# A change to a kernel

A Trainium2 kernel in Tile. Each change is traced through the code before it is run; then its result is given, and at the end why.

## The inputs

The reference program's inputs, by name, type and shape:

~~~text
x: float32 [1, 384, 384, 128]
L0_conv_norm_g: float32 [128]
L0_conv_norm_b: float32 [128]
L0_conv_Wl: float32 [128, 128]
L0_conv_bl: float32 [128]
L0_conv_Wlg: float32 [128, 128]
L0_conv_blg: float32 [128]
L0_conv_Wr: float32 [128, 128]
L0_conv_br: float32 [128]
L0_conv_Wrg: float32 [128, 128]
L0_conv_brg: float32 [128]
L0_conv_onorm_g: float32 [128]
L0_conv_onorm_b: float32 [128]
L0_conv_Wout: float32 [128, 128]
L0_conv_bout: float32 [128]
L0_conv_Wg: float32 [128, 128]
L0_conv_bg: float32 [128]
L1_conv_W_left: float32 [128, 128]
L1_conv_b_left: float32 [128]
L1_conv_W_right: float32 [128, 128]
L1_conv_b_right: float32 [128]
L1_conv_W_gate: float32 [128, 128]
L1_conv_b_gate: float32 [128]
L1_conv_W_eq: float32 [128, 128]
L1_conv_b_eq: float32 [128]
L1_conv_W_out: float32 [128, 128]
L1_conv_b_out: float32 [128]
L1_conv_ln_scale: float32 [128]
L1_conv_ln_bias: float32 [128]
~~~

## The kernel

This version passes the check below.

~~~python
from contextlib import ExitStack
import concourse.bass as bass
import concourse.tile as tile
from concourse import mybir
from concourse.masks import make_identity
from concourse._compat import with_exitstack
F32 = mybir.dt.float32
AF = mybir.ActivationFunctionType
ALU = mybir.AluOpType
PSUM = bass.MemoryType.PSUM
DRAM = bass.MemoryType.DRAM
P = 128
EPS = 1e-5
@with_exitstack
def triangle_then_gated_row_kernel(ctx: ExitStack, tc: tile.TileContext, a: dict, out: bass.AP):
    nc = tc.nc
    x = a["x"].rearrange("b i j c -> (b i) j c")
    y = out.rearrange("b i j c -> (b i) j c")
    N, _, C = x.shape
    H = a["L0_conv_Wl"].shape[1]
    assert C == P and H == P and N % P == 0
    NB = N // P
    G = 64
    NG = N // G
    XR = 16
    RG = 4
    cpool = ctx.enter_context(tc.tile_pool(name="const", bufs=1))
    dpool = ctx.enter_context(tc.tile_pool(name="scratch", bufs=1, space=DRAM))
    lr_d = dpool.tile([H, N, N, 2], F32, name="lr_d")
    core_d = dpool.tile([N, H, N], F32, name="core_d")
    def const(shape, name):
        return cpool.tile(shape, F32, tag=name, name=name)
    def load(dst, src):
        nc.sync.dma_start(out=dst, in_=src)
    def column(name):
        t = const([P, 1], "col_" + name)
        load(t, a[name].rearrange("(p o) -> p o", o=1))
        return t
    def matrix(name):
        t = const([P, P], "mat_" + name)
        load(t, a[name])
        return t
    ident = const([P, P], "ident")
    make_identity(nc, ident)
    avg = const([P, P], "avg")
    nc.vector.memset(avg, 1.0 / P)
    mhalf = const([P, XR], "mhalf")
    nc.vector.memset(mhalf, -0.5)
    wcat = const([P, 4 * H], "wcat")
    bcat = const([1, 4 * H], "bcat")
    for n, (w, b) in enumerate((("Wl", "bl"), ("Wr", "br"), ("Wlg", "blg"), ("Wrg", "brg"))):
        load(wcat[:, n * H:(n + 1) * H], a["L0_conv_" + w])
        load(bcat[:, n * H:(n + 1) * H], a["L0_conv_" + b].rearrange("(o h) -> o h", o=1))
    g0, b0 = column("L0_conv_norm_g"), column("L0_conv_norm_b")
    go, bo = column("L0_conv_onorm_g"), column("L0_conv_onorm_b")
    wout0, bout0 = matrix("L0_conv_Wout"), column("L0_conv_bout")
    wg0, bg0 = matrix("L0_conv_Wg"), column("L0_conv_bg")
    wleft, bleft = matrix("L1_conv_W_left"), column("L1_conv_b_left")
    weq, beq = matrix("L1_conv_W_eq"), column("L1_conv_b_eq")
    wright, bright = matrix("L1_conv_W_right"), column("L1_conv_b_right")
    wgate, bgate = matrix("L1_conv_W_gate"), column("L1_conv_b_gate")
    wout1, bout1 = matrix("L1_conv_W_out"), column("L1_conv_b_out")
    lns, lnb = const([P, C], "lns"), const([P, C], "lnb")
    load(lns, a["L1_conv_ln_scale"].partition_broadcast(P))
    load(lnb, a["L1_conv_ln_bias"].partition_broadcast(P))
    wz = const([P, 4 * H], "wz")
    wc = const([P, C], "wc")
    bz = const([P, 1], "bz")
    with tc.tile_pool(name="prep", bufs=1) as pp, tc.tile_pool(name="prep_ps", bufs=1, space=PSUM) as ps:
        d = pp.tile([P, 1], F32, name="d")
        nc.vector.tensor_sub(d, b0, g0)
        m1 = pp.tile([P, P], F32, name="m1")
        nc.vector.tensor_scalar(m1, avg, d, None, ALU.mult)
        p1 = ps.tile([P, 4 * H], F32, name="p1")
        nc.tensor.matmul(p1, lhsT=m1, rhs=wcat, start=True, stop=False)
        nc.tensor.matmul(p1, lhsT=avg[0:1, :], rhs=bcat, start=False, stop=True)
        nc.vector.scalar_tensor_tensor(wz, wcat, g0, p1, ALU.mult, ALU.add)
        m2 = pp.tile([P, P], F32, name="m2")
        nc.vector.tensor_scalar(m2, avg, go, -1.0, ALU.mult, ALU.mult)
        p2 = ps.tile([P, C], F32, name="p2")
        nc.tensor.matmul(p2, lhsT=m2, rhs=wout0, start=True, stop=True)
        nc.vector.scalar_tensor_tensor(wc, wout0, go, p2, ALU.mult, ALU.add)
        p3 = ps.tile([P, 1], F32, name="p3")
        nc.tensor.matmul(p3, lhsT=wout0, rhs=bo, start=True, stop=True)
        nc.vector.tensor_add(bz, p3, bout0)
        nc.vector.tensor_add(wleft, wleft, weq)
        nc.vector.tensor_add(bleft, bleft, beq)
        nc.vector.tensor_scalar(bright, bright, float(N), None, ALU.mult)
    with tc.tile_pool(name="p1x", bufs=3) as xp, tc.tile_pool(name="p1lr", bufs=2) as lrp, \
         tc.tile_pool(name="p1w", bufs=3) as wp, \
         tc.tile_pool(name="p1t", bufs=2, space=PSUM) as tps, \
         tc.tile_pool(name="p1p", bufs=3, space=PSUM) as pps:
        chunks = [(ig, kb, c) for ig in range(NG) for kb in range(NB) for c in range(G // XR)]
        NQ = XR // 4
        loaded, normed = {}, {}
        def load_chunk(n):
            if n < len(chunks):
                ig, kb, c = chunks[n]
                i0 = ig * G + c * XR
                xt = xp.tile([P, XR, C], F32, tag="xt", name="xt")
                load(xt, x[i0:i0 + XR, kb * P:(kb + 1) * P, :].rearrange("i k c -> k i c"))
                loaded[n] = xt
        lr = {}
        def stats(n, q):
            if q == 0:
                normed[n] = [wp.tile(s, F32, tag=t, name=t) for t, s in
                             (("st", [P, XR, 6]), ("mv", [P, XR, 2]), ("rs", [P, XR]))]
            st, mv, rs = normed[n]
            for r in range(4 * q, 4 * q + 4):
                nc.vector.bn_stats(st[:, r, :], loaded[n][:, r, :])
            for r in range(4 * q, 4 * q + 4):
                nc.vector.bn_aggr(mv[:, r, :], st[:, r, :])
            if q == NQ - 1:
                nc.gpsimd.tensor_scalar(rs, mv[:, :, 1], EPS, 1.0, ALU.add, ALU.mult)
                nc.gpsimd.tensor_tensor(rs, rs, mhalf[:, :XR], ALU.pow)
        def front(n, q):
            xt, (_, mv, rs) = loaded[n], normed[n]
            z = wp.tile([P, 4, C], F32, tag="z", name="z")
            pt = tps.tile([P, 4, P], F32, tag="pt", name="pt")
            for r in range(4):
                rr = 4 * q + r
                nc.vector.tensor_scalar(
                    z[:, r, :], xt[:, rr, :], mv[:, rr, 0:1], rs[:, rr:rr + 1], ALU.subtract, ALU.mult
                )
                nc.tensor.transpose(pt[:, r, :], z[:, r, :], ident)
            zt = wp.tile([P, 4, P], F32, tag="zt", name="zt")
            nc.scalar.activation(zt, pt, AF.Identity, bias=1.0)
            return zt
        def back(n, q, zt):
            ig, kb, c = chunks[n]
            if c == 0 and q == 0:
                lr[ig, kb] = lrp.tile([P, H, G, 2], F32, tag="lr", name="lr")
            t = lr[ig, kb]
            for h2 in range(2):
                pr = pps.tile([P, 2, 4 * H], F32, tag="pr", name="pr")
                for r in range(2):
                    nc.tensor.matmul(pr[:, r, :], lhsT=zt[:, 2 * h2 + r, :], rhs=wz, start=True, stop=True)
                sg = wp.tile([P, 2, 2 * H], F32, tag="sg", name="sg")
                nc.scalar.activation(sg, pr[:, :, 2 * H:], AF.Sigmoid)
                i0 = c * XR + 4 * q + 2 * h2
                nc.vector.tensor_tensor(
                    t[:, :, i0:i0 + 2, :].rearrange("k h i s -> k i s h"),
                    pr[:, :, :2 * H].rearrange("k i (s h) -> k i s h", s=2),
                    sg.rearrange("k i (s h) -> k i s h", s=2),
                    ALU.mult,
                )
            if c == G // XR - 1 and q == NQ - 1:
                nc.sync.dma_start(
                    out=lr_d[:, kb * P:(kb + 1) * P, ig * G:(ig + 1) * G, :].rearrange("h k i s -> k h (i s)"),
                    in_=lr.pop((ig, kb)).rearrange("k h i s -> k h (i s)"),
                )
        for n in range(3):
            load_chunk(n)
        steps = [(n, q) for n in range(len(chunks)) for q in range(NQ)]
        for k in range(NQ + 1):
            stats(*steps[k])
        zt = front(*steps[0])
        for k, (n, q) in enumerate(steps):
            ahead = front(*steps[k + 1]) if k + 1 < len(steps) else None
            back(n, q, zt)
            if k + NQ + 1 < len(steps):
                stats(*steps[k + NQ + 1])
            zt = ahead
            if q == NQ - 1:
                del loaded[n], normed[n]
                load_chunk(n + 3)
    with tc.tile_pool(name="p2in", bufs=4) as inp, tc.tile_pool(name="p2out", bufs=3) as op, \
         tc.tile_pool(name="p2ps", bufs=2, space=PSUM) as ps:
        loaded = {}
        def load_h(h):
            if h < H:
                t = inp.tile([P, NB, N, 2], F32, tag="lrh", name="lrh")
                load(t.rearrange("p b i s -> p b (i s)"), lr_d[h].rearrange("(b p) i s -> p b (i s)", p=P))
                loaded[h] = t
        for h in range(3):
            load_h(h)
        for h in range(H):
            load_h(h + 3)
            t = loaded.pop(h)
            pc = ps.tile([P, NB, 512], F32, tag="pc", name="pc")
            ct = op.tile([P, NB, N], F32, tag="ct", name="ct")
            for ib in range(NB):
                for kb in range(NB):
                    nc.tensor.matmul(
                        pc[:, ib, :N], lhsT=t[:, kb, ib * P:(ib + 1) * P, 0], rhs=t[:, kb, :, 1],
                        start=(kb == 0), stop=(kb == NB - 1),
                    )
                if ib % 2 == 0:
                    nc.vector.tensor_copy(ct[:, ib, :], pc[:, ib, :N])
                else:
                    nc.scalar.copy(ct[:, ib, :], pc[:, ib, :N])
            nc.sync.dma_start(out=core_d[:, h, :].rearrange("(b p) j -> p b j", p=P), in_=ct)
    with tc.tile_pool(name="p3in", bufs=3) as inp, tc.tile_pool(name="p3out", bufs=3) as op, \
         tc.tile_pool(name="p3w", bufs=3) as wp, tc.tile_pool(name="p3s", bufs=4) as sp, \
         tc.tile_pool(name="p3ps", bufs=4, space=PSUM) as ps, \
         tc.tile_pool(name="p3ps2", bufs=2, space=PSUM) as ps2:
        def bank(name):
            return ps.tile([P, 512], F32, tag="bank", name=name)
        def work(name):
            return wp.tile([P, N], F32, tag=name, name=name)
        cols = [slice(b * P, (b + 1) * P) for b in range(NB)]
        loaded, rows = {}, {}
        yts = {}
        def load_rows(i0):
            if i0 < N:
                xt = inp.tile([P, RG, NB, C], F32, tag="xt", name="xt")
                load(xt, x[i0:i0 + RG].rearrange("i (b p) c -> p i b c", p=P))
                ct = inp.tile([P, RG, N], F32, tag="ct", name="ct")
                load(ct, core_d[i0:i0 + RG].rearrange("i h j -> h i j"))
                loaded[i0] = xt, ct
        def block_stats(mv, src):
            st = sp.tile([P, NB, 6], F32, tag="st", name="st")
            for b in range(NB):
                nc.vector.bn_stats(st[:, b, :], src[:, cols[b]])
            for b in range(NB):
                nc.vector.bn_aggr(mv[:, b, :], st[:, b, :])
        def tick(t):
            r0, r1, r2, r3, r4 = (rows.get(t - d) for d in range(5))
            mv = sp.tile([P, 2, NB, 2], F32, tag="mv", name="mv")
            rs = sp.tile([P, 2, NB], F32, tag="rs", name="rs")
            if r1:
                pg = bank("pg")
                nc.tensor.matmul(pg[:, :N], lhsT=wg0, rhs=r1["xT"], start=True, stop=True)
                gT = work("gT")
                nc.scalar.activation(gT, pg[:, :N], AF.Sigmoid, bias=bg0)
            if r3:
                py = ps2.tile([P, 512], F32, tag="py", name="py")
                for s in cols:
                    nc.tensor.matmul(py[:, s], lhsT=r3["u"][:, s], rhs=r3["wo"], start=True, stop=False)
                    nc.tensor.matmul(
                        py[:, s], lhsT=r3["res"][:, s], rhs=ident, start=False, stop=True, is_transpose=True
                    )
                block_stats(mv[:, 1], py)
                r3.update(py=py, mv=mv, rs=rs)
            if r2:
                pl, pg2 = bank("pl"), bank("pg2")
                nc.tensor.matmul(pl[:, N:N + 1], lhsT=wright, rhs=r2["tot"], start=True, stop=True)
                nc.tensor.matmul(pg2[:, :N], lhsT=wgate, rhs=r2["x1T"], start=True, stop=True)
                nc.tensor.matmul(pl[:, :N], lhsT=wleft, rhs=r2["x1T"], start=True, stop=True)
                g2 = work("g2")
                nc.scalar.activation(g2, pg2[:, :N], AF.Sigmoid, bias=bgate)
                rsum = sp.tile([P, 1], F32, tag="rsum", name="rsum")
                nc.vector.tensor_add(rsum, pl[:, N:N + 1], bright)
                wo = wp.tile([P, C], F32, tag="wo", name="wo")
                nc.gpsimd.tensor_scalar(wo, wout1, rsum, 1.0, ALU.mult, ALU.mult)
                res = work("res")
                nc.vector.tensor_scalar(res, r2["x1T"], bout1, None, ALU.add)
                u = work("u")
                nc.vector.scalar_tensor_tensor(u, pl[:, :N], bleft, g2, ALU.add, ALU.mult)
                r2.update(u=u, wo=wo, res=res)
            if r0:
                pxt, pcn = bank("pxt"), bank("pcn")
                pr = ps2.tile([P, 512], F32, tag="pr", name="pr")
                for b, s in enumerate(cols):
                    nc.tensor.transpose(pcn[:, s], r0["c"][:, s], ident)
                for b, s in enumerate(cols):
                    nc.tensor.transpose(pxt[:, s], r0["x"][:, b, :], ident)
                for s in cols:
                    nc.tensor.matmul(pr[:, s], lhsT=r0["c"][:, s], rhs=wc, start=True, stop=True)
                xT = work("xT")
                sums = sp.tile([P, 2], F32, tag="sums", name="sums")
                nc.scalar.activation(xT, pxt[:, :N], AF.Identity, accum_out=sums[:, 0:1])
                block_stats(mv[:, 0], pcn)
                r0.update(xT=xT, sums=sums, pr=pr, rs0=rs)
            lo, hi = (0 if r0 else 1), (2 if r3 else 1)
            if lo < hi:
                nc.gpsimd.tensor_scalar(rs[:, lo:hi], mv[:, lo:hi, :, 1], EPS, 1.0, ALU.add, ALU.mult)
                nc.gpsimd.tensor_tensor(
                    rs[:, lo:hi], rs[:, lo:hi], mhalf[:, :(hi - lo) * NB].rearrange("p (a b) -> p a b", b=NB), ALU.pow
                )
            if r1:
                v = work("v")
                pvt = bank("pvt")
                for b, s in enumerate(cols):
                    nc.scalar.activation(v[:, s], r1["pr"][:, s], AF.Identity, scale=r1["rs0"][:, 0, b:b + 1])
                    nc.tensor.transpose(pvt[:, s], v[:, s], ident)
                gz, x1T = work("gz"), work("x1T")
                tot = sp.tile([P, 1], F32, tag="tot", name="tot")
                nc.vector.scalar_tensor_tensor(
                    gz, pvt[:, :N], bz, gT, ALU.add, ALU.mult, accum_out=r1["sums"][:, 1:2]
                )
                nc.vector.tensor_add(x1T, gz, r1["xT"])
                nc.vector.tensor_add(tot, r1["sums"][:, 0:1], r1["sums"][:, 1:2])
                r1.update(x1T=x1T, tot=tot)
            if r4:
                mv4, rs4, yt = r4["mv"][:, 1], r4["rs"][:, 1], r4["y"]
                nm = sp.tile([P, NB], F32, tag="nm", name="nm")
                nc.vector.scalar_tensor_tensor(nm, mv4[:, :, 0], -1.0, rs4, ALU.mult, ALU.mult)
                for b, s in enumerate(cols):
                    nc.scalar.activation(
                        yt[:, b, :], r4["py"][:, s], AF.Identity, bias=nm[:, b:b + 1], scale=rs4[:, b:b + 1]
                    )
                nc.gpsimd.tensor_tensor(yt, yt, lns.unsqueeze(1).to_broadcast([P, NB, C]), ALU.mult)
                nc.gpsimd.tensor_tensor(yt, yt, lnb.unsqueeze(1).to_broadcast([P, NB, C]), ALU.add)
        load_rows(0)
        load_rows(RG)
        for t in range(N + 4):
            if t < N:
                r = t % RG
                if r == 0:
                    load_rows(t + 2 * RG)
                    xt, ct = loaded.pop(t)
                    yt = op.tile([P, RG, NB, C], F32, tag="yt", name="yt")
                    yts[t] = yt
                rows[t] = {"x": xt[:, r], "c": ct[:, r], "y": yt[:, r]}
            tick(t)
            done = t - 4
            rows.pop(done, None)
            if done >= 0 and done % RG == RG - 1:
                i0 = done - RG + 1
                nc.sync.dma_start(out=y[i0:i0 + RG].rearrange("i (b p) c -> p i b c", p=P), in_=yts.pop(i0))
_INS = [
    "x",
    "L0_conv_norm_g", "L0_conv_norm_b", "L0_conv_Wl", "L0_conv_bl", "L0_conv_Wlg", "L0_conv_blg",
    "L0_conv_Wr", "L0_conv_br", "L0_conv_Wrg", "L0_conv_brg", "L0_conv_onorm_g", "L0_conv_onorm_b",
    "L0_conv_Wout", "L0_conv_bout", "L0_conv_Wg", "L0_conv_bg",
    "L1_conv_W_left", "L1_conv_b_left", "L1_conv_W_right", "L1_conv_b_right", "L1_conv_W_gate",
    "L1_conv_b_gate", "L1_conv_W_eq", "L1_conv_b_eq", "L1_conv_W_out", "L1_conv_b_out",
    "L1_conv_ln_scale", "L1_conv_ln_bias",
]
def kernel(**inputs):
    import numpy as np
    import concourse.bacc as bacc
    from concourse.bass_utils import run_bass_kernel_spmd
    nc = bacc.Bacc("TRN2", target_bir_lowering=False, num_devices=1)
    arrays, aps = {}, {}
    for name in _INS:
        v = np.ascontiguousarray(inputs[name])
        arrays[f"in_{name}_dram"] = v
        aps[name] = nc.dram_tensor(f"in_{name}_dram", v.shape, mybir.dt.from_np(v.dtype), kind="ExternalInput").ap()
    out = nc.dram_tensor("out_0_dram", inputs["x"].shape, F32, kind="ExternalOutput").ap()
    with tile.TileContext(nc, schedule_with_timeline_sim=True) as tc:
        triangle_then_gated_row_kernel(tc, aps, out)
    r = run_bass_kernel_spmd(nc, [arrays], core_ids=[0])
    return r.results[0]["out_0_dram"]
~~~

## The check

Each version is built for the chip and then run in the instruction-level simulator with its race detector on. The run must end, and the outputs must be finite and agree with the reference within bounds. A version can fail by a data race, a semaphore race, a deadlock, NaN or inf, wrong values, a read of memory that it has not written, or a refusal by the build. The simulator fills memory that was never written with NaN and refuses most reads of bytes that still belong to an earlier tile. Tile gives a tile its slot at its first write; tiles of one tag take their slots in the order in which the code first writes them, while other ready work may be reordered; a deadlock over slots is found when the kernel is built. The race detector takes semaphore waits and drains, with what follows from them, as order. Queue order serves between TensorE's matmuls and transposes, except in the row-tile case below; on another engine it does not order a compute instruction's write after an earlier compute instruction's read, whatever the distance. It also counts as data races, when nothing orders them, two engines on one PSUM bank and 32-partition quadrant, reads included; two matmuls from different row tiles of one tiling mode into one bank and quadrant; and two Pool instructions in which different Q7 cores both read or both write the same 16 partitions, the cores being counted from each operand's start partition. A wait on an engine's compute instruction covers its earlier compute instructions. Most reads of SBUF or PSUM bytes last written under another tensor's name are refused, padding included.

## Change 1, to the kernel above

~~~diff
--- before.py
+++ after.py
@@ -48,9 +48,18 @@
     nc.vector.memset(mhalf, -0.5)
     wcat = const([P, 4 * H], "wcat")
     bcat = const([1, 4 * H], "bcat")
-    for n, (w, b) in enumerate((("Wl", "bl"), ("Wr", "br"), ("Wlg", "blg"), ("Wrg", "brg"))):
-        load(wcat[:, n * H:(n + 1) * H], a["L0_conv_" + w])
-        load(bcat[:, n * H:(n + 1) * H], a["L0_conv_" + b].rearrange("(o h) -> o h", o=1))
+    with tc.tile_pool(name="stage", bufs=1) as stp:
+        wst = stp.tile([P, 4 * H], F32, name="wst")
+        bst = stp.tile([1, 4 * H], F32, name="bst")
+        for n, (w, b) in enumerate((("Wl", "bl"), ("Wr", "br"), ("Wlg", "blg"), ("Wrg", "brg"))):
+            load(wst[:, n * H:(n + 1) * H], a["L0_conv_" + w])
+            load(bst[:, n * H:(n + 1) * H], a["L0_conv_" + b].rearrange("(o h) -> o h", o=1))
+        for t, st in ((wcat, wst), (bcat, bst)):
+            for g in range(2):
+                nc.vector.tensor_copy(
+                    t[:, g * 2 * H:(g + 1) * 2 * H].rearrange("p (h s) -> p s h", s=2),
+                    st[:, g * 2 * H:(g + 1) * 2 * H].rearrange("p (s h) -> p s h", s=2),
+                )
     g0, b0 = column("L0_conv_norm_g"), column("L0_conv_norm_b")
     go, bo = column("L0_conv_onorm_g"), column("L0_conv_onorm_b")
     wout0, bout0 = matrix("L0_conv_Wout"), column("L0_conv_bout")
@@ -90,22 +99,23 @@
          tc.tile_pool(name="p1w", bufs=3) as wp, \
          tc.tile_pool(name="p1t", bufs=2, space=PSUM) as tps, \
          tc.tile_pool(name="p1p", bufs=3, space=PSUM) as pps:
-        chunks = [(ig, kb, c) for ig in range(NG) for kb in range(NB) for c in range(G // XR)]
+        chunks = [(kb, ig, c) for kb in range(NB) for ig in range(NG) for c in range(G // XR)]
         NQ = XR // 4
+        HS = H // NQ
         loaded, normed = {}, {}
         def load_chunk(n):
             if n < len(chunks):
-                ig, kb, c = chunks[n]
+                kb, ig, c = chunks[n]
                 i0 = ig * G + c * XR
                 xt = xp.tile([P, XR, C], F32, tag="xt", name="xt")
                 load(xt, x[i0:i0 + XR, kb * P:(kb + 1) * P, :].rearrange("i k c -> k i c"))
                 loaded[n] = xt
-        lr = {}
+        lr, full = {}, []
         def stats(n, q):
             if q == 0:
                 normed[n] = [wp.tile(s, F32, tag=t, name=t) for t, s in
-                             (("st", [P, XR, 6]), ("mv", [P, XR, 2]), ("rs", [P, XR]))]
-            st, mv, rs = normed[n]
+                             (("st", [P, XR, 6]), ("mv", [P, XR, 2]), ("rs", [P, XR]), ("sh", [P, XR]))]
+            st, mv, rs, sh = normed[n]
             for r in range(4 * q, 4 * q + 4):
                 nc.vector.bn_stats(st[:, r, :], loaded[n][:, r, :])
             for r in range(4 * q, 4 * q + 4):
@@ -113,21 +123,34 @@
             if q == NQ - 1:
                 nc.gpsimd.tensor_scalar(rs, mv[:, :, 1], EPS, 1.0, ALU.add, ALU.mult)
                 nc.gpsimd.tensor_tensor(rs, rs, mhalf[:, :XR], ALU.pow)
-        def front(n, q):
-            xt, (_, mv, rs) = loaded[n], normed[n]
+                nc.gpsimd.tensor_tensor(sh, mv[:, :, 0], rs, ALU.mult)
+                nc.gpsimd.tensor_scalar(sh, sh, -1.0, 1.0, ALU.mult, ALU.add)
+        def scale(n, q):
+            xt, (_, _, rs, sh) = loaded[n], normed[n]
             z = wp.tile([P, 4, C], F32, tag="z", name="z")
+            for r in range(4):
+                rr = 4 * q + r
+                nc.gpsimd.tensor_scalar(
+                    z[:, r, :], xt[:, rr, :], rs[:, rr:rr + 1], sh[:, rr:rr + 1], ALU.mult, ALU.add
+                )
+            return z
+        def front(z):
             pt = tps.tile([P, 4, P], F32, tag="pt", name="pt")
             for r in range(4):
-                rr = 4 * q + r
-                nc.vector.tensor_scalar(
-                    z[:, r, :], xt[:, rr, :], mv[:, rr, 0:1], rs[:, rr:rr + 1], ALU.subtract, ALU.mult
-                )
                 nc.tensor.transpose(pt[:, r, :], z[:, r, :], ident)
             zt = wp.tile([P, 4, P], F32, tag="zt", name="zt")
-            nc.scalar.activation(zt, pt, AF.Identity, bias=1.0)
+            nc.scalar.copy(zt, pt)
             return zt
+        def store_slice():
+            if full:
+                kb, ig, hs, t = full.pop(0)
+                nc.sync.dma_start(
+                    out=lr_d[hs:hs + HS, kb * P:(kb + 1) * P, ig * G:(ig + 1) * G, :].rearrange(
+                        "h k i s -> k h (i s)"),
+                    in_=t[:, hs:hs + HS].rearrange("k h i s -> k h (i s)"),
+                )
         def back(n, q, zt):
-            ig, kb, c = chunks[n]
+            kb, ig, c = chunks[n]
             if c == 0 and q == 0:
                 lr[ig, kb] = lrp.tile([P, H, G, 2], F32, tag="lr", name="lr")
             t = lr[ig, kb]
@@ -139,31 +162,36 @@
                 nc.scalar.activation(sg, pr[:, :, 2 * H:], AF.Sigmoid)
                 i0 = c * XR + 4 * q + 2 * h2
                 nc.vector.tensor_tensor(
-                    t[:, :, i0:i0 + 2, :].rearrange("k h i s -> k i s h"),
-                    pr[:, :, :2 * H].rearrange("k i (s h) -> k i s h", s=2),
-                    sg.rearrange("k i (s h) -> k i s h", s=2),
+                    t[:, :, i0:i0 + 2, :],
+                    pr[:, :, :2 * H].rearrange("k i (h s) -> k h i s", s=2),
+                    sg.rearrange("k i (h s) -> k h i s", s=2),
                     ALU.mult,
                 )
             if c == G // XR - 1 and q == NQ - 1:
-                nc.sync.dma_start(
-                    out=lr_d[:, kb * P:(kb + 1) * P, ig * G:(ig + 1) * G, :].rearrange("h k i s -> k h (i s)"),
-                    in_=lr.pop((ig, kb)).rearrange("k h i s -> k h (i s)"),
-                )
+                full.extend((kb, ig, hs, t) for hs in range(0, H, HS))
         for n in range(3):
             load_chunk(n)
         steps = [(n, q) for n in range(len(chunks)) for q in range(NQ)]
-        for k in range(NQ + 1):
+        AHEAD = NQ + 3
+        for k in range(AHEAD):
             stats(*steps[k])
-        zt = front(*steps[0])
+        zs = {k: scale(*steps[k]) for k in range(2)}
+        zt = front(zs.pop(0))
         for k, (n, q) in enumerate(steps):
-            ahead = front(*steps[k + 1]) if k + 1 < len(steps) else None
+            if k + 2 < len(steps):
+                zs[k + 2] = scale(*steps[k + 2])
+            ahead = front(zs.pop(k + 1)) if k + 1 < len(steps) else None
             back(n, q, zt)
-            if k + NQ + 1 < len(steps):
-                stats(*steps[k + NQ + 1])
+            if k + AHEAD < len(steps):
+                stats(*steps[k + AHEAD])
             zt = ahead
             if q == NQ - 1:
                 del loaded[n], normed[n]
                 load_chunk(n + 3)
+            elif q == 0:
+                store_slice()
+        while full:
+            store_slice()
     with tc.tile_pool(name="p2in", bufs=4) as inp, tc.tile_pool(name="p2out", bufs=3) as op, \
          tc.tile_pool(name="p2ps", bufs=2, space=PSUM) as ps:
         loaded = {}
~~~

### Trace

1. The hunks in order.
 - Hunk 1: new pool `stage` with `wst` [P,512] and `bst` [1,512]; four `tensor_copy` calls fill `wcat` and `bcat` in permuted column order.
 - Hunk 2: chunk order becomes (kb, ig, c); `HS` = 32; list `full`; fourth stats tile `sh` [P,16].
 - Hunk 3: Pool computes `sh`; `scale` on Pool writes `z`; `front(z)` only transposes and copies; `store_slice` stores a quarter of an `lr` tile.
 - Hunk 4: the multiply's access patterns change; `full.extend` replaces the store; `AHEAD` = 7; `zs` holds scaled tiles two steps ahead; the remaining slices drain at the end.

2. Does the column permutation agree on both ends? The source `"p (s h) -> p s h"` puts Wl at s=0 and Wr at s=1. The destination `"p (h s) -> p s h"` places element (s,h) at column 2h+s of the 256-column group. Group 1 does the same for Wlg and Wrg, and `bcat` takes the same map. `p1` and `wz` work column by column, so they carry the order. In `back`, `pr[:, :, :2 * H]` and `sg` are both read as `(h s)`, so left value h meets left gate h. The output `t[:, :, i0:i0 + 2, :]` is k h i s, matching both inputs. Every operand has three free dimensions, and only `pr` is in PSUM, which suits the VectorE rule of one PSUM tensor input. The orders agree.

3. Is `z` the same number as before? Formerly `zt` was ((x−mean)·rs) transposed plus 1. Now `sh` = mean·rs·(−1)+1, and `z` = x·rs+sh = (x−mean)·rs+1. The bias has moved ahead of the transpose, and `nc.scalar.copy(zt, pt)` adds nothing. The +1 that `wz` relies on for its bias sum occurs exactly once.

4. Operand legality: the Pool instructions touch `mv`, `rs`, `sh`, `xt` and `z`, all SBUF; `pt` is read by ScalarE. The Trainium skill's GPSIMD reference denies Pool PSUM. Both pointer scalars are F32 [P,1], and all operands start at partition 0, so each core stays on its own 16 partitions.

5. Stats lookahead by hand. The prologue runs steps 0..6: chunk 0 whole, chunk 1 q0..2. `scale` of steps 0 and 1 follows chunk 0's `rs` and `sh`. At k=0 (chunk 0, q0), stats(step 7) = chunk 1 q3 finishes `sh` of chunk 1; its first scale, step 4, comes at k=2. At k=1, stats(step 8) opens chunk 2, loaded in the prologue. In general chunk n+1's `sh` is written at k=4n and first used at k=4n+2; chunk n+2's stats start at k=4n+1, its load having been issued at the end of chunk n−1. At the tail, `k + AHEAD < len(steps)` and `k + 2 < len(steps)` stop cleanly, and the last pop is key len−1, which exists.

6. Do three slots suffice? Stats tiles of n+3 open at k=4n+5, while the last `scale` of chunk n is at k=4n+1. The `xt` load for n+3 is issued at k=4n+3, also afterwards. `z` of step k+2 reuses the slot of k−1, whose transposes were issued at iteration k−2. No first write precedes a needed reader in program order, so no cycle forms here.

7. `rs` used to be written by Pool and read by DVE; now Pool does both, as for `sh`. Queue order does not order Pool's write after Pool's earlier read, so does something else? The write of `rs` for n+3 waits for `mv` of n+3 from `bn_aggr`. That follows `bn_stats` of `loaded[n+3]`, which waits for its DMA. That DMA takes the slot of `xt` n, which Pool's `scale(n, 3)` must have finished reading. The last reads of `rs` and `sh` of chunk n are those same instructions. The chain of waits orders the pair. For `z`, PE's transposes stand between successive Pool writes of a slot. The successive writes of `sh` within a chunk are read-after-write dependencies Tile tracks.

8. Deferred stores. Tile T0 (chunks 0..3) fills at chunk 3 q3, and four entries go into `full`. Its slices go out at q0 of chunks 4, 5, 6 and 7. T1 is written during 4..7 in the second slot and queued at chunk 7 q3. T2's first write is in `back` of chunk 8 q0, after T0's last store in program order. The pop then at chunk 8 is T1's first slice, so `full` never exceeds four. At the end `while full` drains the last tile. Slices hs=0,32,64,96 cover H; kb and ig come from the tuple. All 64 i positions are written before a slice leaves: 4 chunks × 4 q × 2 h2 × 2.

9. Could the sync queue block? The store at chunk 7 q0 stands behind the load of chunk 9, which waits for chunk 6's `xt`; neither needs T2. Phase 2 reads each `lr_d[h]` after every slice that holds h, by Tile's DRAM dependency. `lr` entries stay in the dict, but release depends on accessors, not on Python references.

10. Stage bytes. Every part of `wst` and `bst` is loaded before it is copied: four 128-column pieces each. If `prep` lands on those bytes, `d` is written by DVE after DVE reads of `wst`. Is that unordered? The release of `wst` depends on all its accessors, so Tile has the dependency; `m1` also waits for `d` on DVE. No printed line shows a missing wait, though whether `prep` shares these addresses is not shown. Opening later `cpool` tiles after `stage` closes is likewise an allocator matter with nothing printed against it.

11. Space: SBUF growth is about 192 bytes for `sh` and 4 KiB for a pool closed early. Phase 1 has `lr` 128 KiB, `xt` 24, `wp` about 20 and constants about 13, near 185 KiB of about 208. PSUM stays at 2 plus 6 banks.

12. Nothing fails in the traced steps. The riskiest new access is Pool rewriting `rs` and `sh` after its own reads, which the chain of waits in step 7 orders. The residual doubt is reuse of the stage bytes. The forecast is that the version passes.

Verdict before the run: it passes the check (chance of passing: 86 in 100).

### Result

The version passed the check. It also gave the right result on a Trainium2 chip.

## Why change 1 passed

A near version read memory that it had not written, or went out of bounds:

~~~text
RuntimeError: Attempt to read data for sbuf tensor rs_266 (id: 56) accessed memory that's uninitialized
~~~

From that version to this one:

~~~diff
--- before.py
+++ after.py
@@ -173,5 +173,6 @@
             load_chunk(n)
         steps = [(n, q) for n in range(len(chunks)) for q in range(NQ)]
-        for k in range(NQ):
+        AHEAD = NQ + 3
+        for k in range(AHEAD):
             stats(*steps[k])
         zs = {k: scale(*steps[k]) for k in range(2)}
@@ -182,6 +183,6 @@
             ahead = front(zs.pop(k + 1)) if k + 1 < len(steps) else None
             back(n, q, zt)
-            if k + NQ < len(steps):
-                stats(*steps[k + NQ])
+            if k + AHEAD < len(steps):
+                stats(*steps[k + AHEAD])
             zt = ahead
             if q == NQ - 1:
~~~

The place most easily broken is the lookahead of the statistics. `rs` and `sh` of a chunk are written only when `q == NQ - 1`, yet `scale(*steps[k + 2])` reads them two iterations before the step's `back`. Chunk n's first scale, step 4n, is issued at k = 4n−2, ahead of that iteration's `stats`. Its last statistics step, 4n+3, must therefore be issued by k = 4n−3, so the lookahead must be at least 6. `AHEAD = NQ + 3` gives 7: step 4n+3 is issued at k = 4n−4, and chunk 1's in iteration 0, with its scale in iteration 2.

The near version used `NQ`, 4. Its step 7 came at k = 3, after step 4 had been scaled at k = 2. The Pool instruction then read `rs` with no earlier writer. The message names `rs_266` as uninitialized; that it is chunk 1's tile is likely, not stated. The rule, from the code and the message, is that a read traced before its tile's writer has no writer to wait for.

The kernel before the change scaled one step ahead and kept statistics `NQ + 1` ahead: step 7 at k = 2, step 4 scaled at k = 3.

The trace in hindsight. The deciding step is 5, which puts chunk n+1's `sh` at k=4n and its first use at k=4n+2; the recount agrees, and `rs` is written in the same `stats` call. Step 12 gave the reuse of `rs` and `sh` slots as the riskiest access, while the near run broke on the lookahead of step 5. Step 10 rested on a placement of `stage` and `prep` that is not printed; the pass settles that doubt for the simulator, and the chip's right result agrees.

To carry over. When a software pipeline gets another stage ahead of the consumer, recompute for the first and a general chunk the iteration that issues the last producer of a per-chunk value, and check that it precedes the first consumer in program order.
